# A change to a kernel

A Trainium2 kernel in raw Bass. Each change is traced through the code before it is run; then its result is given, and at the end why.

## The inputs

From the reference program:

~~~python
kernel_name = 'mk_seq_postln_d2_jaxref_r8_6ba805'
~~~

The reference program's inputs, by name, type and shape:

~~~text
L0_attn_inputs: float32 [16, 256, 128]
L0_attn_ln1_g: float32 [128]
L0_attn_ln1_b: float32 [128]
L0_attn_ln2_g: float32 [128]
L0_attn_ln2_b: float32 [128]
L0_attn_tm_mix_k: float32 [128]
L0_attn_tm_mix_v: float32 [128]
L0_attn_tm_mix_r: float32 [128]
L0_attn_tm_Wk: float32 [128, 128]
L0_attn_tm_Wv: float32 [128, 128]
L0_attn_tm_Wr: float32 [128, 128]
L0_attn_time_decay: float32 [128]
L0_attn_time_first: float32 [128]
L0_attn_Wo: float32 [128, 128]
L0_attn_cm_mix_k: float32 [128]
L0_attn_cm_mix_r: float32 [128]
L0_attn_cm_Wk: float32 [128, 512]
L0_attn_cm_Wv: float32 [512, 128]
L0_attn_cm_Wr: float32 [128, 128]
L0_ffn_router_w: float32 [128, 8]
L0_ffn_router_b: float32 [8]
L0_ffn_w1: float32 [8, 128, 1024]
L0_ffn_b1: float32 [8, 1024]
L0_ffn_w2: float32 [8, 512, 128]
L0_ffn_b2: float32 [8, 128]
L1_attn_W_qkv: float32 [128, 384]
L1_attn_qn_w: float32 [128]
L1_attn_kn_w: float32 [128]
L1_attn_W_out: float32 [128, 128]
L1_attn_b_out: float32 [128]
L1_ffn_gamma_x: float32 [128]
L1_ffn_gamma_slot: float32 [128]
L1_ffn_slot_embeds: float32 [8, 64, 128]
L1_ffn_w1: float32 [128, 512]
L1_ffn_w2: float32 [512, 128]
~~~

## The kernel

This version passes the check below. Parts that the changes do not touch are left out, as marked.

~~~python
from contextlib import ExitStack
import concourse.bass as bass
from concourse import mybir
ALU = mybir.AluOpType
ACT = mybir.ActivationFunctionType
F32 = mybir.dt.float32
BF16 = mybir.dt.bfloat16
I32 = mybir.dt.int32
AX = mybir.AxisListType.X
P = 128
U = 2
C_IDENT, C_UPPER, C_BLOCK, C_HEADS = 0, 128, 256, 384
C_FIRST, C_TILE, C_COUNT, C_RESET, C_DIAG, C_END = 400, 408, 448, 480, 736, 752
(V_G1, V_B1, V_G2, V_B2, V_MK, V_MV, V_MR, V_CK, V_CR, V_DECAY, V_FIRST, V_QN, V_N) = range(13)
R_KN, R_BOUT, R_GX, R_GS, R_N = range(5)
class Chain:
    def __init__(self, eng, sem, turn=0, per_turn=0):
        self.eng, self.sem, self.turn, self.per_turn, self.n = eng, sem, turn, per_turn, 0
    def step(self, ins):
        ins.then_inc(self.sem, 1)
        self.n += 1
        return self.n
    def wait(self, n=None):
        n = self.n if n is None else n
        self.eng.wait_ge(self.sem, self.turn * self.per_turn + n if self.per_turn else n)
    def close(self):
        assert self.n == self.per_turn, f"per_turn should be {self.n}"
def settle(eng, sem, value, passed):
    eng.wait_ge(sem, value)
    eng.sem_inc(passed, 1)
def two_layer_kernel(nc, x_in, vecs_in, rows_in, consts_in, w, out):
    SEQ, T, D = x_in.shape
    NT = T // P
    TILES = SEQ * NT
    TURNS = SEQ // U
    HID = w["cm_Wk"].shape[1]
    HC = HID // P
    E, _, GLU = w["w1"].shape
    XH = GLU // 2
    XC = XH // P
    XTILES = U * -(-(TILES + E - 1) // U)
    HEADS = C_FIRST - C_HEADS
    DH = D // HEADS
    SLOTS = w["slots"].shape[0]
    SC = SLOTS // P
# ... lines 46 to 52 stand in the diff
        rwkv_sems = ExitStack()
        used_semaphores = []
        expert_sems = ExitStack()
        expert_semaphores = []
        def sem(name, scope=ctx):
            made = scope.enter_context(nc.semaphore(name))
            if scope is rwkv_sems:
                used_semaphores.append(made)
            if scope is expert_sems:
                expert_semaphores.append(made)
            return made
        def pair(name, scope=ctx):
            return [sem(f"{name}{u}", scope) for u in range(U)]
        def sb(name, shape, dt=F32, scope=ctx):
            return scope.enter_context(nc.sbuf_tensor(name, shape, dt))
        banks = ctx.enter_context(nc.psum_tensor("banks", [P, 8, 512], F32))
        def bank(u, k, lo=0, hi=512):
            return banks[:, 4 * u + k, lo:hi]
        consts = sb("consts", [P, C_END])
        vecs = sb("vecs", [P, V_N])
        rows = sb("rows", [P, R_N, D])
        router_b = sb("router_b", [P, E])
        ident = consts[:, C_IDENT:C_IDENT + P]
        ones_bf = sb("ones_bf", [P, P], BF16)
# ... lines 77 to 79 left out
        zeros = sb("zeros", [P, D])
# ... lines 81 to 87 left out
        ffn_w1 = sb("ffn_w1", [P, HID])
        ffn_w2 = sb("ffn_w2", [P, HC, D])
# ... lines 90 to 98 stand in the diff
        expert_w_sem = sem("expert_weights_loaded")
        layer1_w_sem = sem("layer1_weights_loaded")
        gx_sem = sem("gamma_x_loaded")
# ... lines 102 to 107 stand in the diff
        prep = ExitStack()
        def vec(k):
# ... lines 110 to 119 left out
        zero_made = sem("zero_made", rwkv_sems)
        ones_made = sem("ones_made", rwkv_sems)
        vec_prep = sem("vec_prep", rwkv_sems)
        decay_exp = sem("decay_exp", rwkv_sems)
        with nc.Block() as block:
            @block.sync
            def _(sp):
                sp.dma_start(consts[:, :], consts_in).then_inc(consts_in_sem, 16)
                sp.dma_start(vecs[:, :], vecs_in).then_inc(consts_in_sem, 16)
                for n in mixed:
                    sp.dma_start(mixed[n][1][:, :], w[n]).then_inc(rwkv_w_sem, 16)
                sp.dma_start(wo[:, :], w["Wo"]).then_inc(rwkv_w_sem, 16)
                sp.dma_start(cm_wv[:, :, :], w["cm_Wv"].rearrange("(c p) d -> p c d", p=P)).then_inc(rwkv_w_sem, 16)
                sp.dma_start(router_w[:, :], w["router_w"]).then_inc(rwkv_w_sem, 16)
            @block.scalar
            def _(act):
                act.dma_start(b1_rows[:, :], w["b1"].rearrange("e (c f) -> (e c) f", f=P)
                              ).then_inc(rows_in_sem, 16)
                act.dma_start(b2_rows[:, :, :], w["b2"].partition_broadcast(P)).then_inc(rows_in_sem, 16)
                act.wait_ge(consts_in_sem, 32)
                act.activation(exp_decay[:, :], vec(V_DECAY), ACT.Exp).then_inc(decay_exp, 1)
                act.dma_start(rows[:, :, :], rows_in.partition_broadcast(P)).then_inc(rows_in_sem, 16)
                act.dma_start(router_b[:, :], w["router_b"].partition_broadcast(P)).then_inc(rows_in_sem, 16)
            @block.gpsimd
            def _(pool):
                pool.memset(zeros[:, :], 0.0).then_inc(zero_made, 1)
                pool.memset(ones_bf[:, :], 1.0).then_inc(ones_made, 1)
                pool.memset(eps[:, EPS_LN, :], 1e-5).then_inc(ones_made, 1)
                pool.memset(eps[:, EPS_TM, :], 1e-3).then_inc(ones_made, 1)
                pool.memset(eps[:, EPS_RMS, :], 1e-6).then_inc(ones_made, 1)
                pool.memset(neg_half[:, :], -0.5).then_inc(ones_made, 1)
            @block.vector
            def _(dve):
# ... lines 153 to 168 left out
        rw = ExitStack()
        def bufs(name, shape, dt=F32, scope=rw):
            return [sb(f"{name}{u}", shape, dt, scope) for u in range(U)]
# ... lines 172 to 178 left out
        normed3 = bufs("normed3", [P, NT, D])
# ... lines 180 to 193 left out
        x1 = bufs("x1", [P, NT, D])
# ... lines 195 to 200 left out
        R = {n: pair(n, rwkv_sems) for n in """x_in_loaded x_res_loaded
            var1 var2 var3 rstd1 rstd2 rstd3 normed1_ready normed2_ready normed3_ready
# ... lines 203 to 208 stand in the diff
        vec_c = sem("vec_c", rwkv_sems)
        pool_rwkv = {k: sem(f"pool_rwkv{k}", rwkv_sems) for k in (1, 2, 3)}
# ... lines 211 to 225 stand in the diff
            @block.sync
            def _(sp):
                def step(parts, n, m, c, r):
                    if "N" in parts:
                        for u in range(U):
                            sp.wait_ge(R["normed1_ready"][u], n * NT + NT)
                            sp.dma_start(x_in_rows[u][:, :, :], x_rows[bass.ds(n * U + u, 1)].squeeze(0)
                                         ).then_inc(R["x_in_loaded"][u], 16)
                    if "M" in parts:
                        for u in range(U):
                            sp.wait_ge(R["x01_ready"][u], m + 1)
                            sp.dma_start(x_res[u][:, :, :], x_rows[bass.ds(m * U + u, 1)].squeeze(0)
                                         ).then_inc(R["x_res_loaded"][u], 16)
                    if "R" in parts:
                        for u in range(U):
# ... lines 241 to 250 stand in the diff
                        sp.dma_start(w_qkv[:, :], w["W_qkv"]).then_inc(layer1_w_sem, 16)
                        sp.dma_start(w_out[:, :], w["W_out"]).then_inc(layer1_w_sem, 16)
                        sp.dma_start(ffn_w1[:, :], w["ffn_w1"]).then_inc(layer1_w_sem, 16)
                        sp.dma_start(ffn_w2[:, :, :], w["ffn_w2"].rearrange("(c p) d -> p c d", p=P)).then_inc(layer1_w_sem, 16)
# ... lines 255 to 260 stand in the diff
                    for j in range(NT):
                        last = pe.transpose(dst[:, j * P:(j + 1) * P], src[:, j, :], ident)
# ... lines 263 to 267 left out
                def step(parts, n, m, c, r):
# ... lines 269 to 274 left out
                    def channel_keys(u, k, dst):
                        mixed_columns(dst, h2_cols[u], "cm_Wk", k * P, (k + 1) * P).then_inc(R["kc_ready"][u], 1)
                    def receptance(u):
                        pe.wait_ge(R["relu_ready"][u], c * 2 + 1)
                        now, before = mixed["cm_Wr"]
                        for j in range(NT):
                            dst = bank(u, 3, j * D, (j + 1) * D)
                            pe.matmul(dst, h2_cols[u][:, 1 + j * P:1 + (j + 1) * P], now[:, :],
                                      start=True, stop=False)
# ... lines 284 to 289 stand in the diff
                            mixed_columns(bank(u, 1, 0, T), h1_cols[u], "tm_Wk", 0, D)
                            mixed_columns(bank(u, 1, T, 2 * T), h1_cols[u], "tm_Wv", 0, D
# ... lines 292 to 337 left out
                    if "N" in parts:
                        for u in range(U):
                            pe.wait_ge(R["normed1_ready"][u], n * NT + 2 * NT)
# ... lines 341 to 346 stand in the diff
            @block.scalar
            def _(act):
                def normalise(k, t, u, src, dst):
                    rstd, shift = norms[k][1:]
# ... lines 351 to 356 stand in the diff
                                       ).then_inc(R[f"normed{k}_ready"][u], 1)
                def step(parts, n, m, c, r):
# ... lines 359 to 372 left out
                    def relus(u, half):
                        act.wait_ge(R["kc_ready"][u], c * HC + 2 * half + 2)
# ... lines 375 to 377 left out
                    def squares(u, half):
                        act.wait_ge(R["relu_ready"][u], c * 2 + half + 1)
# ... lines 380 to 431 left out
            def _(pool):
                for u in range(U):
                    pool.memset(h1_cols[u][:, 0:1], 0.0).then_inc(borders_set, 1)
# ... lines 435 to 440 stand in the diff
                    p.step(pool.tensor_tensor(rstd[u][:, :], mean_var[u][:, :, 1], eps[:, e, :], ALU.add))
                    p.step(pool.tensor_scalar(shift[u][:, :], mean_var[u][:, :, 0], -1.0, None, ALU.mult))
                    p.wait()
                    p.step(pool.tensor_tensor(rstd[u][:, :], rstd[u][:, :], neg_half[:, 0:NT], ALU.pow))
                    p.wait()
                    pool.tensor_tensor(shift[u][:, :], shift[u][:, :], rstd[u][:, :], ALU.mult
                                       ).then_inc(R[f"rstd{k}"][u], 1)
                def step(parts, n, m, c, r):
                    p1 = Chain(pool, pool_rwkv[1], n, 3 * U)
                    p2 = Chain(pool, pool_rwkv[2], m, 3 * U)
                    p3 = Chain(pool, pool_rwkv[3], c, 3 * U)
# ... lines 452 to 457 stand in the diff
                        for u in range(U):
                            to_rstd(p2, 2, EPS_TM, m, u)
                    if "C" in parts:
                        to_rstd(p3, 3, EPS_LN, c, 1)
                    if "M" in parts:
                        for u in range(U):
# ... lines 464 to 477 stand in the diff
                    settle(dve, q.sem, q.turn * q.per_turn + q.n, vec_passed)
                    for j in range(NT):
                        dve.bn_aggr(norms[k][0][u][:, j, :], moments[u][:, j, :]).then_inc(R[f"var{k}"][u], 1)
                def exponents(q, m, u):
# ... lines 482 to 485 left out
                    q.wait()
                    dve.scalar_tensor_tensor(delta[u][:, :], key, vec(V_FIRST), peak[u][:, 0:T],
                                             ALU.add, ALU.subtract).then_inc(R["delta_ready"][u], 1)
# ... lines 489 to 501 left out
                def kept_part(q, m, u, state_run):
                    dve.wait_ge(R["exps_ready"][u], m * 3 + 3)
                    q.wait(state_run)
# ... lines 505 to 507 left out
                def both_parts(q, u, kept):
                    q.wait(kept)
                    return q.step(dve.tensor_tensor(frac[u][:, :, :], frac[u][:, :, :], take[u][:, 0, :, :], ALU.add))
                def inverse(q, u, both):
                    q.wait(both)
                    return q.step(dve.reciprocal(recip[u][:, :], frac[u][:, 1, :]))
                def receive(q, m, u):
                    dve.wait_ge(R["r_done"][u], m + 1)
                    return q.step(dve.scalar_tensor_tensor(frac[u][:, 0, :], r_tanh[u][:, :], 1.0,
                                                           frac[u][:, 0, :], ALU.add, ALU.mult))
                def mixed_values(q, u, received):
# ... lines 519 to 543 stand in the diff
                def first_sum(q, m, u):
                    dve.wait_ge(R["wo_ready"][u], m + 1)
                    dve.wait_ge(R["x_res_loaded"][u], m * 16 + 16)
                    dve.wait_ge(R["x01_ready"][u], m + 1)
# ... lines 548 to 554 stand in the diff
                    q.step(dve.scalar_tensor_tensor(gated[u][:, :, :], rc_tanh[u][:, :, :], 1.0,
                                                    by_rows(bank(u, 2, 0, T)), ALU.add, ALU.mult))
                    dve.wait_ge(R["x01_ready"][u], c + 2)
                    q.wait()
                    q.step(dve.scalar_tensor_tensor(gated[u][:, :, :], gated[u][:, :, :], 0.5,
                                                    x01[u][:, :, :], ALU.mult, ALU.add))
                    q.wait()
                    stats(q, 3, gated, u)
                def step(parts, n, m, c, r):
                    qn = Chain(dve, vec_n, n, U * NT)
                    qm = Chain(dve, vec_m, m, 16)
                    qc = Chain(dve, vec_c, c, 8)
                    if "M" in parts:
                        for u in range(U):
                            exponents(qm, m, u)
                    if "N" in parts:
                        for u in range(U):
# ... lines 572 to 678 stand in the diff
        w1 = [bufs(f"w1_{parity}", [P, GLU]) for parity in range(2)]
        xg = bufs("xg", [P, D])
        xg_cols = bufs("xg_cols", [P, P])
# ... lines 682 to 687 stand in the diff
        xg_loaded = pair("xg_loaded", expert_sems)
        xg_turned = pair("xg_turned", expert_sems)
        xg_cols_ready = pair("xg_cols_ready", expert_sems)
        lin_ready = pair("lin_ready", expert_sems)
        gate_in_ready = pair("gate_in_ready", expert_sems)
        gate_ready = pair("gate_ready", expert_sems)
        hidden_ready = pair("hidden_ready", expert_sems)
        down_ready = pair("down_ready", expert_sems)
        y_rows_ready = pair("y_rows_ready", expert_sems)
# ... lines 697 to 711 left out
        with nc.Block() as block:
            @block.gpsimd
            def _(pool):
                for used in used_semaphores:
                    pool.sem_clear(used)
            @block.sync
            def _(sp):
                def step(parts, i, h):
# ... lines 720 to 737 stand in the diff
                                 ).then_inc(w1_loaded[parity][u], 16)
                for turn in range(2):
# ... lines 740 to 745 stand in the diff
                def expert_of(turn, u):
                    return pe.value_load(tile_expert[0:1, bass.ds(turn * U + u, 1)], min_val=0, max_val=E - 1)
                def step(parts, i, h):
                    s = i * 2 + h
                    for u in range(U):
                        if "S" in parts and u < pairs_of(parts, "S"):
                            e2 = expert_of(s, u)
                            pe.wait_ge(hidden_ready[u], s + 1)
                            pe.wait_ge(y_rows_ready[u], s + 1)
                            dst = bank(u, 3, 0, D)
# ... lines 756 to 785 left out
            def _(act):
                def step(parts, i, h):
                    s = i * 2 + h
                    for u in range(U):
                        if "F" in parts and u < pairs_of(parts, "F"):
                            e1 = act.value_load(tile_expert[0:1, bass.ds((s + 1) * U + u, 1)], min_val=0, max_val=E - 1)
                            act.wait_ge(gate_in_ready[u], s + 2)
                            for c in range(XC):
                                act.activation(gate[u][:, c, :], bank(u, 2, c * P, (c + 1) * P), ACT.Sigmoid,
                                               bias=b1_cols[:, bass.ds(e1 * GC + XC + c, 1)]
                                               ).then_inc(gate_ready[u], 1)
                    for u in range(U):
                        if "T" in parts:
                            act.wait_ge(xg_turned[u], s + 4)
                            act.activation(xg_cols[u][:, :], bank(u, 0, 0, P), ACT.Copy).then_inc(xg_cols_ready[u], 1)
                act.wait_ge(b1_turned, 1)
                act.activation(b1_cols[:, :], bank(0, 0, 0, E * GC), ACT.Copy).then_inc(b1_cols_ready, 1)
                act.wait_ge(b1_cols_ready, 1)
                expert_pipeline(act, step)
            @block.vector
            def _(dve):
                def step(parts, i, h):
                    s = i * 2 + h
                    for u in range(U):
                        if "S" in parts and u < pairs_of(parts, "S"):
# ... lines 811 to 813 left out
                            dve.tensor_tensor(y_rows[u][:, :], bank(u, 3, 0, D),
                                              b2_rows[:, bass.ds(e2, 1), :].squeeze(1), ALU.add
                                              ).then_inc(y_rows_ready[u], 1)
                        if "F" in parts and u < pairs_of(parts, "F"):
                            e1 = dve.value_load(tile_expert[0:1, bass.ds((s + 1) * U + u, 1)], min_val=0, max_val=E - 1)
                            dve.wait_ge(lin_ready[u], s + 2)
                            for c in range(XC):
                                dve.wait_ge(gate_ready[u], (s + 1) * XC + c + 1)
                                last = dve.scalar_tensor_tensor(hidden[u][:, c, :], bank(u, 1, c * P, (c + 1) * P),
                                                                b1_cols[:, bass.ds(e1 * GC + c, 1)], gate[u][:, c, :],
                                                                ALU.add, ALU.mult)
                            last.then_inc(hidden_ready[u], 1)
                dve.wait_ge(b1_cols_ready, 1)
# ... lines 827 to 832 stand in the diff
        with nc.Block() as block:
            @block.gpsimd
            def _(pool):
                for used in expert_semaphores[0::2]:
                    pool.sem_clear(used)
            @block.vector
            def _(dve):
                for used in expert_semaphores[1::2]:
                    dve.sem_clear(used)
        expert_sems.close()
        l1 = ExitStack()
        def bufs(name, shape, dt=F32, scope=l1):
            return [sb(f"{name}{u}", shape, dt, scope) for u in range(U)]
# ... lines 846 to 917 left out
        S = {n: pair(n, l1) for n in names}
# ... lines 919 to 921 left out
        def pipeline(eng, step):
            def place(turn, k):
# ... lines 924 to 940 left out
        with nc.Block() as block:
            @block.sync
            def _(sp):
                def step(at, parts):
                    if "C" in parts:
                        u, n = at(-2)
                        sp.wait_ge(S["final_ready"][u], n * NT + NT)
                        sp.dma_start(out_rows[bass.ds(n * 2 + u, 1)].squeeze(0), final[u][:, :, :]
                                     ).then_inc(S["final_stored"][u], 16)
                pipeline(sp, step)
                for u in range(U):
                    sp.wait_ge(S["final_stored"][u], 16 + 16 * TURNS)
            @block.tensor
            def _(pe):
                def turn(dst, src, u, done):
# ... lines 956 to 958 left out
                def step(at, parts):
# ... lines 960 to 1063 left out
                    if f:
# ... lines 1065 to 1071 left out
                        for s in range(SC):
                            dst = banks[:, 4 + s // 2, P + (s % 2) * N129:P + (s % 2 + 1) * N129]
# ... lines 1074 to 1099 left out
            def _(act):
# ... lines 1101 to 1157 left out
            def _(pool):
# ... lines 1159 to 1226 left out
            def _(dve):
# ... lines 1228 to 1403 left out
def kernel(**inputs):
# ... lines 1405 to 1410 left out
    def give(name, a):
        a = _np.ascontiguousarray(a)
        arrays[name] = a
        return nc.dram_tensor(name, a.shape, _mybir.dt.from_np(a.dtype), kind="ExternalInput").ap()
# ... lines 1415 to 1417 left out
    consts = give("consts_dram", _constants(_np))
# ... lines 1419 to 1426 left out
~~~

## The check

Each version is built for the chip and then run in the instruction-level simulator with its race detector on. The run must end, and the outputs must be finite and agree with the reference within bounds. A version can fail by a data race, a semaphore race, a deadlock, NaN or inf, wrong values, a read of memory that it has not written, or a refusal by the build. The simulator fills memory that was never written with NaN and refuses most reads of bytes that still belong to an earlier tile.

## Change 1, to the kernel above

~~~diff
--- before.py
+++ after.py
@@ -46,7 +46,10 @@
     N129 = D + 1
     x_rows = x_in.rearrange("s (j p) d -> s p j d", p=P)
     out_rows = out.rearrange("s (j p) d -> s p j d", p=P)
-    sorted_x = nc.dram_tensor("sorted_x", [XTILES * P, D], F32, kind="Internal").ap()
+    REGION = TILES * P + P
+    SPARE = XTILES - TILES
+    SORTED_ROWS = E * REGION + SPARE * P
+    sorted_x = nc.dram_tensor("sorted_x", [SORTED_ROWS, D], F32, kind="Internal").ap()
     sorted_y = nc.dram_tensor("sorted_y", [(TILES + E - 1) * P, D], F32, kind="Internal").ap()
     ctx = ExitStack()
     with ctx:
@@ -90,9 +93,14 @@
         slot_rows = sb("slot_rows", [P, SC, D])
         gx_col = sb("gx_col", [P, 1])
         xa = sb("xa", [P, TILES, D])
-        logits = sb("logits", [P, TILES, E])
         slot_of = sb("slot_of", [P, TILES], I32)
         tile_expert = sb("tile_expert", [P, XTILES], I32)
+        tile_row = sb("tile_row", [P, XTILES], I32)
+        place_f = sb("place_f", [P, TILES])
+        first_of = sb("first_of", [P, TILES])
+        of_expert = sb("of_expert", [P, TILES, E])
+        moved = sb("moved", [P, E])
+        moved_by = sb("moved_by", [P, TILES])
         consts_in_sem = sem("consts_loaded")
         rows_in_sem = sem("rows_loaded")
         rwkv_w_sem = sem("rwkv_weights_loaded")
@@ -102,6 +110,7 @@
         zeroed_sem = sem("sorted_x_zeroed")
         vec_passed = sem("vec_passed")
         pool_passed = sem("pool_passed")
+        sp_passed = sem("sp_passed")
         scattered = sem("rows_scattered")
         y_stored = pair("expert_rows_stored")
         layer0 = ExitStack()
@@ -203,6 +212,43 @@
             turned1 turned2 h1_ready h2_ready kv_ready r_ready r_done delta_ready args_ready exps_ready y_ready
             wo_ready x1_ready x01_ready kc_ready relu_ready sq_ready rc_ready rc_done cv_ready
             turned3 xa_cols_ready logits_ready take_ready xa_saved""".split()}
+        TURN_TILES = U * NT
+        logits = sb("logits", [P, TURN_TILES, E], scope=rw)
+        best = sb("best", [P, TURN_TILES], scope=rw)
+        candidate = sb("candidate", [P, TURN_TILES, E], scope=rw)
+        preferred = sb("preferred", [P, TURN_TILES, E], scope=rw)
+        first_best = sb("first_best", [P, TURN_TILES], scope=rw)
+        chosen = sb("chosen", [P, TURN_TILES + 1, E], BF16, scope=rw)
+        upper_bf = sb("upper_bf", [P, P], BF16, scope=rw)
+        place = sb("place", [P, TURN_TILES + 1, E], scope=rw)
+        own_place = sb("own_place", [P, TURN_TILES, E], scope=rw)
+        slot_now = sb("slot_now", [P, TURN_TILES], I32, scope=rw)
+        stage = bufs("stage", [P, NT, D])
+        region = sb("region", [P, E], scope=rw)
+        counted = sb("counted", [P, E], scope=rw)
+        more_than = sb("more_than", [P, E, TILES], scope=rw)
+        tiles_of = sb("tiles_of", [P, E], scope=rw)
+        tiles_end = sb("tiles_end", [P, E], scope=rw)
+        skipped = sb("skipped", [P, E], scope=rw)
+        ended = sb("ended", [P, XTILES, E], scope=rw)
+        expert_f = sb("expert_f", [P, XTILES], scope=rw)
+        row_f = sb("row_f", [P, XTILES], scope=rw)
+        end_row = sb("end_row", [P, E], I32, scope=rw)
+        preference = consts[:, C_FIRST:C_FIRST + E]
+        tile_number = consts[:, C_TILE:C_TILE + XTILES]
+        full_tiles = consts[:, C_COUNT:C_COUNT + TILES]
+        restart = consts[:, C_RESET:C_RESET + E * TILES]
+        vec_r = sem("vec_r", rwkv_sems)
+        vec_route = sem("vec_route", rwkv_sems)
+        pool_place = sem("pool_place", rwkv_sems)
+        candidates_ready = sem("candidates_ready", rwkv_sems)
+        preferred_ready = sem("preferred_ready", rwkv_sems)
+        chosen_ready = sem("chosen_ready", rwkv_sems)
+        ranks_ready = sem("ranks_ready", rwkv_sems)
+        places_ready = sem("places_ready", rwkv_sems)
+        slots_ready = sem("slots_of_turn_ready", rwkv_sems)
+        stage_ready = pair("stage_ready", rwkv_sems)
+        end_rows_ready = sem("end_rows_ready", rwkv_sems)
         borders_set = sem("borders_set", rwkv_sems)
         vec_n = sem("vec_n", rwkv_sems)
         vec_m = sem("vec_m", rwkv_sems)
@@ -211,15 +257,17 @@
         def by_rows(ap):
             return ap.rearrange("p (j d) -> p j d", d=D)
         FULL = "NMCR"
+        def follows(turn):
+            return not isinstance(turn, int) or turn > 0
         def pipeline(eng, step):
             def place(s):
                 return s + 2, s + 1, s, s - 1
             def live(s):
                 return "".join(part for part, t in zip(FULL, place(s)) if 0 <= t < TURNS)
-            for s in range(-2, 1):
+            for s in range(-2, 2):
                 step(live(s), *place(s))
-            with eng.Fori(0, TURNS - 3) as i:
-                step(FULL, i + 3, i + 2, i + 1, i)
+            with eng.Fori(0, TURNS - 4) as i:
+                step(FULL, i + 4, i + 3, i + 2, i + 1)
             for s in range(TURNS - 2, TURNS + 1):
                 step(live(s), *place(s))
         with nc.Block() as block:
@@ -241,10 +289,14 @@
                             sp.wait_ge(R["normed3_ready"][u], r * NT + NT)
                             sp.dma_start(xa[:, bass.ds((r * U + u) * NT, NT), :], normed3[u][:, :, :]
                                          ).then_inc(R["xa_saved"][u], 16)
+                        if follows(r):
+                            sp.wait_ge(scattered, r * 16 * TURN_TILES)
+                        for u in range(U):
+                            sp.dma_start(stage[u][:, :, :], normed3[u][:, :, :]).then_inc(stage_ready[u], 16)
                     if parts == "NM":
                         sp.wait_ge(zero_made, 1)
-                        sp.dma_start(sorted_x.rearrange("(t p) d -> p t d", p=P),
-                                     zeros[:, :].unsqueeze(1).to_broadcast([P, XTILES, D])).then_inc(zeroed_sem, 16)
+                        sp.dma_start(sorted_x[E * REGION:SORTED_ROWS, :].rearrange("(t p) d -> p t d", p=P),
+                                     zeros[:, :].unsqueeze(1).to_broadcast([P, SPARE, D])).then_inc(zeroed_sem, 16)
                     if parts == "NMC":
                         sp.dma_start(w2[:, :, :, :], w["w2"].rearrange("e (c p) d -> p e c d", p=P)
                                      ).then_inc(expert_w_sem, 16)
@@ -255,6 +307,10 @@
                         sp.dma_start(slot_rows[:, :, :], w["slots"].rearrange("(c p) d -> p c d", p=P)).then_inc(layer1_w_sem, 16)
                         sp.dma_start(gx_col[:, :], rows_in[R_GX:R_GX + 1, :].rearrange("o d -> d o")).then_inc(gx_sem, 16)
                 pipeline(sp, step)
+                sp.wait_ge(end_rows_ready, 1)
+                for e in range(E):
+                    row = sp.value_load(end_row[0:1, e:e + 1], min_val=0, max_val=E * REGION - P)
+                    sp.dma_start(sorted_x[bass.ds(row, P), :], zeros[:, :]).then_inc(zeroed_sem, 16)
             @block.tensor
             def _(pe):
                 def turn(dst, src, done):
@@ -284,6 +340,19 @@
                             last = pe.matmul(dst, h2_cols[u][:, j * P:(j + 1) * P], before[:, :],
                                              start=False, stop=True)
                         last.then_inc(R["rc_ready"][u], 1)
+                    def ranks():
+                        pe.wait_ge(chosen_ready, r + 1)
+                        at = T + 2 * NT * E
+                        def dst(first):
+                            return bank(1, 0, at + first * E, at + (TURN_TILES + 1) * E)
+                        pe.matmul(dst(0), upper_bf[:, :], chosen[:, :, :].rearrange("p t e -> p (t e)"),
+                                  start=True, stop=False, skip_group_check=True)
+                        for t in range(TURN_TILES):
+                            rest = TURN_TILES - t
+                            last = pe.matmul(dst(t + 1).rearrange("p (t e) -> p t e", e=E), ones_bf[:, :],
+                                             chosen[:, t:t + 1, :].to_broadcast([P, rest, E]),
+                                             start=False, stop=(t == TURN_TILES - 1), skip_group_check=True)
+                        last.then_inc(ranks_ready, 1)
                     if "M" in parts:
                         for u in range(U):
                             pe.wait_ge(R["h1_ready"][u], m + 1)
@@ -341,6 +410,8 @@
                             if "M" in parts:
                                 pe.wait_ge(R["take_ready"][u], m + 1)
                             turn(bank(u, 1), normed1[u], R["turned1"][u])
+                    if "R" in parts:
+                        ranks()
                     if "M" in parts:
                         time_mixing_out(1)
                 pipeline(pe, step)
@@ -351,6 +422,7 @@
                     act.wait_ge(R[f"rstd{k}"][u], t + 1)
                     if k == 3:
                         act.wait_ge(R["xa_saved"][u], t * 16 + 16)
+                        act.wait_ge(stage_ready[u], t * 16 + 16)
                     for j in range(NT):
                         act.activation(dst[u][:, j, :], src[u][:, j, :], ACT.Identity,
                                        bias=shift[u][:, j:j + 1], scale=rstd[u][:, j:j + 1]
@@ -435,6 +507,10 @@
                     pool.memset(h2_cols[u][:, 0:1], 0.0).then_inc(borders_set, 1)
                     pool.memset(peak[u][:, 0:1], -1e38).then_inc(borders_set, 1)
                     pool.memset(state[u][:, 0:1], 0.0).then_inc(borders_set, 1)
+                pool.memset(chosen[:, TURN_TILES, :], 0.0).then_inc(borders_set, 1)
+                for e in range(E):
+                    pool.memset(place[:, TURN_TILES, e:e + 1], float(e * REGION)).then_inc(borders_set, 1)
+                    pool.memset(region[:, e:e + 1], float(e * REGION)).then_inc(borders_set, 1)
                 def to_rstd(p, k, e, t, u):
                     mean_var, rstd, shift = norms[k]
                     pool.wait_ge(R[f"var{k}"][u], t * NT + NT)
@@ -452,6 +528,11 @@
                     if "N" in parts:
                         for u in range(U):
                             to_rstd(p1, 1, EPS_TM, n, u)
+                    if "R" in parts:
+                        pool.wait_ge(candidates_ready, r + 1)
+                        pool.tensor_tensor(preferred[:, :, :], candidate[:, :, :],
+                                           preference.unsqueeze(1).to_broadcast([P, TURN_TILES, E]), ALU.mult
+                                           ).then_inc(preferred_ready, 1)
                     if "C" in parts:
                         to_rstd(p3, 3, EPS_LN, c, 0)
                     if "M" in parts:
@@ -464,14 +545,41 @@
                             pool.wait_ge(R["x1_ready"][u], m + 1)
                             pool.tensor_tensor(x01[u][:, :, :], x_res[u][:, :, :], x1[u][:, :, :], ALU.add
                                                ).then_inc(R["x01_ready"][u], 1)
+                    if "R" in parts:
+                        q = Chain(pool, pool_place, r, 6)
+                        pool.wait_ge(places_ready, r + 1)
+                        q.step(pool.tensor_tensor(own_place[:, :, :], place[:, 0:TURN_TILES, :],
+                                                  chosen[:, 0:TURN_TILES, :], ALU.mult))
+                        half = E // 2
+                        while half:
+                            q.wait()
+                            q.step(pool.tensor_tensor(own_place[:, :, 0:half], own_place[:, :, 0:half],
+                                                      own_place[:, :, half:2 * half], ALU.add))
+                            half //= 2
+                        q.wait()
+                        if follows(r):
+                            settle(pool, scattered, r * 16 * TURN_TILES, pool_passed)
+                        pool.tensor_copy(slot_now[:, :], own_place[:, :, 0]).then_inc(slots_ready, 1)
+                        q.step(pool.tensor_copy(place_f[:, bass.ds(r * TURN_TILES, TURN_TILES)], own_place[:, :, 0]))
+                        q.step(pool.tensor_copy(first_of[:, bass.ds(r * TURN_TILES, TURN_TILES)], first_best[:, :]))
+                        q.close()
+                        settle(pool, slots_ready, r + 1, pool_passed)
+                        for u in range(U):
+                            settle(pool, stage_ready[u], r * 16 + 32, pool_passed)
+                            for j in range(NT):
+                                t = u * NT + j
+                                pool.indirect_dma_start(sorted_x,
+                                                        bass.IndirectOffsetOnAxis(ap=slot_now[:, t:t + 1], axis=0),
+                                                        stage[u][:, j, :], None).then_inc(scattered, 16)
                 pipeline(pool, step)
             @block.vector
             def _(dve):
-                dve.wait_ge(borders_set, 4 * U)
+                dve.wait_ge(borders_set, 4 * U + 1 + 2 * E)
                 for u in range(U):
                     dve.sem_inc(R["normed1_ready"][u], NT)
                     dve.sem_inc(R["x01_ready"][u], 1)
                     dve.sem_inc(R["xa_saved"][u], 16)
+                    dve.sem_inc(stage_ready[u], 16)
                 def stats(q, k, src, u):
                     for j in range(NT):
                         q.step(dve.bn_stats(moments[u][:, j, :], src[u][:, j, :]))
@@ -519,25 +627,59 @@
                     q.wait(received)
                     dve.tensor_tensor(y_cols[u][:, :], frac[u][:, 0, :], recip[u][:, :], ALU.mult
                                       ).then_inc(R["y_ready"][u], 1)
-                def save_logits(r):
+                wide = [P, TURN_TILES, E]
+                def save_logits(q, r):
                     for u in range(U):
                         dve.wait_ge(R["logits_ready"][u], r + 1)
-                        dve.tensor_tensor(logits[:, bass.ds((r * U + u) * NT, NT), :],
-                                          bank(u, 0, T, T + NT * E).rearrange("p (j e) -> p j e", e=E),
-                                          router_b[:, :].unsqueeze(1).to_broadcast([P, NT, E]), ALU.add)
-                def weighted_values(q, m, between):
+                        q.step(dve.tensor_tensor(logits[:, u * NT:(u + 1) * NT, :],
+                                                 bank(u, 0, T, T + NT * E).rearrange("p (j e) -> p j e", e=E),
+                                                 router_b[:, :].unsqueeze(1).to_broadcast([P, NT, E]), ALU.add))
+                def best_logit(q):
+                    q.wait(2)
+                    q.step(dve.tensor_reduce(best[:, :], logits[:, :, :], AX, ALU.max))
+                def candidates(q):
+                    q.wait(3)
+                    dve.tensor_tensor(candidate[:, :, :], logits[:, :, :],
+                                      best[:, :].unsqueeze(2).to_broadcast(wide), ALU.is_ge
+                                      ).then_inc(candidates_ready, 1)
+                def first_candidate(q, r):
+                    dve.wait_ge(preferred_ready, r + 1)
+                    q.step(dve.tensor_reduce(first_best[:, :], preferred[:, :, :], AX, ALU.max))
+                def choice(q):
+                    q.wait(4)
+                    dve.tensor_tensor(chosen[:, 0:TURN_TILES, :], first_best[:, :].unsqueeze(2).to_broadcast(wide),
+                                      preference.unsqueeze(1).to_broadcast(wide), ALU.is_equal
+                                      ).then_inc(chosen_ready, 1)
+                def places(r):
+                    at = T + 2 * NT * E
+                    full = [P, TURN_TILES + 1, E]
+                    dve.wait_ge(ranks_ready, r + 1)
+                    dve.tensor_tensor(place[:, :, :],
+                                      bank(1, 0, at, at + (TURN_TILES + 1) * E).rearrange("p (t e) -> p t e", e=E),
+                                      place[:, TURN_TILES:TURN_TILES + 1, :].to_broadcast(full), ALU.add
+                                      ).then_inc(places_ready, 1)
+                def weighted_values(q, m, qr, r):
                     take_values(m, 0)
                     state0 = run_state(q, m, 0)
                     kept0 = kept_part(q, m, 0, state0)
                     both0 = both_parts(q, 0, kept0)
                     inverse(q, 0, both0)
-                    between()
+                    if qr:
+                        save_logits(qr, r)
                     take_values(m, 1)
+                    if qr:
+                        best_logit(qr)
                     received0 = receive(q, m, 0)
+                    if qr:
+                        candidates(qr)
                     state1 = run_state(q, m, 1)
                     mixed_values(q, 0, received0)
                     kept1 = kept_part(q, m, 1, state1)
+                    if qr:
+                        first_candidate(qr, r)
                     both1 = both_parts(q, 1, kept1)
+                    if qr:
+                        choice(qr)
                     inverse(q, 1, both1)
                     received1 = receive(q, m, 1)
                     mixed_values(q, 1, received1)
@@ -548,7 +690,6 @@
                     dve.tensor_tensor(x1[u][:, :, :], x_res[u][:, :, :], by_rows(bank(u, 0, 0, T)),
                                       ALU.add).then_inc(R["x1_ready"][u], 1)
                     dve.wait_ge(R["x1_ready"][u], m + 1)
-                    stats(q, 2, x1, u)
                 def second_sum(q, c, u):
                     dve.wait_ge(R["rc_done"][u], c + 1)
                     dve.wait_ge(R["cv_ready"][u], c + 1)
@@ -572,107 +713,58 @@
                             dve.wait_ge(R["x_in_loaded"][u], n * 16 + 16)
                             stats(qn, 1, x_in_rows, u)
                         qn.close()
+                    qr = Chain(dve, vec_r, r, 4) if "R" in parts else None
                     if "M" in parts:
-                        weighted_values(qm, m, lambda: save_logits(r) if "R" in parts else None)
+                        weighted_values(qm, m, qr, r)
                     elif "R" in parts:
-                        save_logits(r)
+                        save_logits(qr, r)
+                        best_logit(qr)
+                        candidates(qr)
+                        first_candidate(qr, r)
+                        choice(qr)
+                    if qr:
+                        qr.close()
                     if "C" in parts:
                         second_sum(qc, c, 0)
                     if "M" in parts:
                         for u in range(U):
                             first_sum(qm, m, u)
+                            if u == 1 and "R" in parts:
+                                places(r)
+                            stats(qm, 2, x1, u)
                         qm.close()
+                    elif "R" in parts:
+                        places(r)
                     if "C" in parts:
                         second_sum(qc, c, 1)
                         qc.close()
+                dve.tensor_copy(upper_bf[:, :], consts[:, C_UPPER:C_UPPER + P])
                 pipeline(dve, step)
-        rw.close()
-        layer0.close()
-        route = ExitStack()
-        best = sb("best", [P, TILES], scope=route)
-        candidate = sb("candidate", [P, TILES, E], scope=route)
-        chosen = sb("chosen", [P, TILES, E], scope=route)
-        chosen_bf = sb("chosen_bf", [P, TILES, E], BF16, scope=route)
-        upper_bf = sb("upper_bf", [P, P], BF16, scope=route)
-        in_tile = sb("in_tile", [P, E, TILES], scope=route)
-        so_far = sb("so_far", [P, E, TILES], scope=route)
-        more_than = sb("more_than", [P, E, TILES], scope=route)
-        tiles_of = sb("tiles_of", [P, E], scope=route)
-        tiles_end = sb("tiles_end", [P, E], scope=route)
-        first_row = sb("first_row", [P, E], scope=route)
-        place = sb("place", [P, TILES, E], scope=route)
-        place_sum = sb("place_sum", [P, TILES], scope=route)
-        ended = sb("ended", [P, XTILES, E], scope=route)
-        expert_f = sb("expert_f", [P, XTILES], scope=route)
-        vec_route = sem("vec_route", rwkv_sems)
-        chosen_ready = sem("chosen_ready", rwkv_sems)
-        counts_ready = sem("counts_ready", rwkv_sems)
-        places_ready = sem("places_ready", rwkv_sems)
-        rank = banks[:, 0, 0:TILES * E].rearrange("p (t e) -> p t e", e=E)
-        count = banks[:, 1, 0:TILES * E].rearrange("p (t e) -> p t e", e=E)
-        preference = consts[:, C_FIRST:C_FIRST + E]
-        tile_number = consts[:, C_TILE:C_TILE + XTILES]
-        full_tiles = consts[:, C_COUNT:C_COUNT + TILES]
-        restart = consts[:, C_RESET:C_RESET + E * TILES]
-        with nc.Block() as block:
-            @block.vector
-            def _(dve):
                 c = Chain(dve, vec_route)
                 def then(ins):
                     c.wait(c.step(ins))
-                wide = [P, TILES, E]
-                then(dve.tensor_copy(upper_bf[:, :], consts[:, C_UPPER:C_UPPER + P]))
-                then(dve.tensor_reduce(best[:, :], logits[:, :, :], AX, ALU.max))
-                then(dve.tensor_tensor(candidate[:, :, :], logits[:, :, :],
-                                       best[:, :].unsqueeze(2).to_broadcast(wide), ALU.is_ge))
-                then(dve.tensor_tensor(candidate[:, :, :], candidate[:, :, :],
-                                       preference.unsqueeze(1).to_broadcast(wide), ALU.mult))
-                then(dve.tensor_reduce(best[:, :], candidate[:, :, :], AX, ALU.max))
-                then(dve.tensor_tensor(chosen[:, :, :], best[:, :].unsqueeze(2).to_broadcast(wide),
-                                       preference.unsqueeze(1).to_broadcast(wide), ALU.is_equal))
-                dve.tensor_copy(chosen_bf[:, :, :], chosen[:, :, :]).then_inc(chosen_ready, 1)
-                dve.wait_ge(counts_ready, 1)
-                then(dve.tensor_copy(in_tile[:, :, :], count.rearrange("p t e -> p e t")))
-                then(dve.tensor_tensor_scan(so_far[:, :, :].rearrange("p e t -> p (e t)"), restart,
-                                            in_tile[:, :, :].rearrange("p e t -> p (e t)"),
-                                            0.0, ALU.mult, ALU.add))
-                then(dve.tensor_tensor(more_than[:, :, :],
-                                       so_far[:, :, TILES - 1:TILES].to_broadcast([P, E, TILES]),
+                counts = place[:, TURN_TILES, :]
+                dve.wait_ge(places_ready, TURNS)
+                dve.tensor_copy(end_row[:, :], counts).then_inc(end_rows_ready, 1)
+                then(dve.tensor_tensor(counted[:, :], counts, region[:, :], ALU.subtract))
+                then(dve.tensor_tensor(more_than[:, :, :], counted[:, :].unsqueeze(2).to_broadcast([P, E, TILES]),
                                        full_tiles.unsqueeze(1).to_broadcast([P, E, TILES]), ALU.is_gt))
                 then(dve.tensor_reduce(tiles_of[:, :], more_than[:, :, :], AX, ALU.add))
+                c.step(dve.tensor_scalar(skipped[:, :], tiles_of[:, :], -float(P), float(REGION), ALU.mult, ALU.add))
                 then(dve.tensor_tensor_scan(tiles_end[:, :], restart[:, 1:1 + E], tiles_of[:, :],
                                             0.0, ALU.mult, ALU.add))
-                then(dve.tensor_tensor(first_row[:, :], tiles_end[:, :], tiles_of[:, :], ALU.subtract))
-                then(dve.tensor_scalar(first_row[:, :], first_row[:, :], float(P), None, ALU.mult))
-                then(dve.tensor_tensor(so_far[:, :, :], so_far[:, :, :], in_tile[:, :, :], ALU.subtract))
-                then(dve.tensor_tensor(place[:, :, :], rank, so_far[:, :, :].rearrange("p e t -> p t e"), ALU.add))
-                then(dve.tensor_tensor(place[:, :, :], place[:, :, :],
-                                       first_row[:, :].unsqueeze(1).to_broadcast(wide), ALU.add))
-                then(dve.tensor_tensor(place[:, :, :], place[:, :, :], chosen[:, :, :], ALU.mult))
-                then(dve.tensor_reduce(place_sum[:, :], place[:, :, :], AX, ALU.add))
-                dve.tensor_copy(slot_of[:, :], place_sum[:, :]).then_inc(places_ready, 1)
                 then(dve.tensor_tensor(ended[:, :, :], tiles_end[:, :].unsqueeze(1).to_broadcast([P, XTILES, E]),
                                        tile_number.unsqueeze(2).to_broadcast([P, XTILES, E]), ALU.is_le))
                 then(dve.tensor_reduce(expert_f[:, :], ended[:, :, :], AX, ALU.add))
-                then(dve.tensor_scalar(expert_f[:, :], expert_f[:, :], float(E - 1), None, ALU.min))
-                then(dve.tensor_copy(tile_expert[:, :], expert_f[:, :]))
-            @block.tensor
-            def _(pe):
-                flat = chosen_bf[:, :, :].rearrange("p t e -> p (t e)")
-                pe.wait_ge(chosen_ready, 1)
-                pe.matmul(banks[:, 0, 0:TILES * E], upper_bf[:, :], flat, start=True, stop=True)
-                pe.matmul(banks[:, 1, 0:TILES * E], ones_bf[:, :], flat, start=True, stop=True
-                          ).then_inc(counts_ready, 1)
-            @block.gpsimd
-            def _(pool):
-                pool.wait_ge(places_ready, 1)
-                pool.wait_ge(zeroed_sem, 16)
-                for u in range(U):
-                    pool.wait_ge(R["xa_saved"][u], 16 + 16 * TURNS)
-                for t in range(TILES):
-                    pool.indirect_dma_start(sorted_x, bass.IndirectOffsetOnAxis(ap=slot_of[:, t:t + 1], axis=0),
-                                            xa[:, t, :], None).then_inc(scattered, 16)
-        route.close()
+                dve.tensor_scalar(tile_expert[:, :], expert_f[:, :], float(E - 1), None, ALU.min)
+                then(dve.tensor_tensor(ended[:, :, :], ended[:, :, :],
+                                       skipped[:, :].unsqueeze(1).to_broadcast([P, XTILES, E]), ALU.mult))
+                then(dve.tensor_reduce(row_f[:, :], ended[:, :, :], AX, ALU.add))
+                dve.scalar_tensor_tensor(tile_row[:, :], tile_number, float(P), row_f[:, :], ALU.mult, ALU.add)
+                then(dve.tensor_tensor(moved[:, :], tiles_end[:, :], tiles_of[:, :], ALU.subtract))
+                dve.scalar_tensor_tensor(moved[:, :], moved[:, :], float(P), region[:, :], ALU.mult, ALU.subtract)
+        rw.close()
+        layer0.close()
         ex = ExitStack()
         def bufs(name, shape, dt=F32, scope=ex):
             return [sb(f"{name}{u}", shape, dt, scope) for u in range(U)]
@@ -682,6 +774,7 @@
         gate = bufs("gate", [P, XC, P])
         hidden = bufs("hidden", [P, XC, P])
         y_rows = bufs("y_rows", [P, D])
+        vec_moved = sem("vec_moved", expert_sems)
         b1_turned = sem("b1_turned", expert_sems)
         b1_cols_ready = sem("b1_cols_ready", expert_sems)
         w1_loaded = [pair(f"w1_{parity}_loaded", expert_sems) for parity in range(2)]
@@ -720,18 +813,21 @@
                     s = i * 2 + h
                     for u in range(U):
                         if "T" in parts:
-                            sp.wait_ge(xg_turned[u], s + 3)
-                            sp.dma_start(xg[u][:, :], sorted_x[bass.ds(((s + 2) * U + u) * P, P), :]
+                            row = row_of(s + 2, u)
+                            settle(sp, xg_turned[u], s + 3, sp_passed)
+                            sp.dma_start(xg[u][:, :], sorted_x[bass.ds(row, P), :]
                                          ).then_inc(xg_loaded[u], 16)
                     for u in range(U):
                         if "T" in parts and "S" in parts:
-                            sp.wait_ge(lin_ready[u], s + 1)
+                            settle(sp, lin_ready[u], s + 1, sp_passed)
                             load_w1(s + 2, h, u)
                     for u in range(U):
                         if "S" in parts and u < pairs_of(parts, "S"):
                             sp.wait_ge(y_rows_ready[u], s + 2)
                             sp.dma_start(sorted_y[bass.ds((s * U + u) * P, P), :], y_rows[u][:, :]
                                          ).then_inc(y_stored[u], 16)
+                def row_of(turn, u):
+                    return sp.value_load(tile_row[0:1, bass.ds(turn * U + u, 1)], min_val=0, max_val=SORTED_ROWS - P)
                 def load_w1(turn, parity, u):
                     e = sp.value_load(tile_expert[0:1, bass.ds(turn * U + u, 1)], min_val=0, max_val=E - 1)
                     sp.dma_start(w1[parity][u][:, :], w["w1"][bass.ds(e, 1), :, :].squeeze(0)
@@ -740,6 +836,7 @@
                     for u in range(U):
                         load_w1(turn, turn, u)
                 sp.wait_ge(scattered, 16 * TILES)
+                sp.wait_ge(zeroed_sem, 16 + 16 * E)
                 expert_pipeline(sp, step)
             @block.tensor
             def _(pe):
@@ -827,6 +924,15 @@
                 for u in range(U):
                     dve.sem_inc(y_rows_ready[u], 1)
                     dve.sem_inc(y_stored[u], 16)
+                c = Chain(dve, vec_moved)
+                wide = [P, TILES, E]
+                preference = consts[:, C_FIRST:C_FIRST + E]
+                c.wait(c.step(dve.tensor_tensor(of_expert[:, :, :], first_of[:, :].unsqueeze(2).to_broadcast(wide),
+                                                preference.unsqueeze(1).to_broadcast(wide), ALU.is_equal)))
+                c.wait(c.step(dve.tensor_tensor(of_expert[:, :, :], of_expert[:, :, :],
+                                                moved[:, :].unsqueeze(1).to_broadcast(wide), ALU.mult)))
+                c.wait(c.step(dve.tensor_reduce(moved_by[:, :], of_expert[:, :, :], AX, ALU.add)))
+                dve.tensor_tensor(slot_of[:, :], place_f[:, :], moved_by[:, :], ALU.add)
                 expert_pipeline(dve, step)
         ex.close()
         rwkv_sems.close()
~~~

### Trace

1. Hunks in order.
- Setup: `sorted_x` becomes E regions of `REGION` rows plus `SPARE` tiles.
- Long-lived SBUF: `tile_row`, `place_f`, `first_of`, `of_expert`, `moved` and `moved_by` are added. `logits` moves to scope `rw`.
- Semaphores: `sp_passed` is added, plus many routing semaphores in `rwkv_sems`.
- `pipeline`: one more static step, and a Fori of TURNS-4.
- SP: `stage` copies, a SPARE zero fill, and E zero fills at `end_row`.
- PE: `ranks()` in bank(1,0).
- ACT: a wait on `stage_ready`.
- Pool: memsets, `preferred`, slot arithmetic and the scatter in each turn.
- DVE: the split choice, `places`, `stats` moved out of `first_sum`, and final tables.
- The route block is removed, with its waits on `zeroed_sem` and `xa_saved`.
- Expert block: `row_of`, settles, a wait on `zeroed_sem`, and `slot_of` arithmetic with `vec_moved`.

2. Sizes. The constant offsets give E=8, TILES=32 and XTILES=40. T is taken as 256, so NT=2, TURNS=8 and TURN_TILES=4. REGION=4224, SPARE=8 and SORTED_ROWS=33792+1024. The ranks slice is 288 to 328, inside the 512 columns of the bank.

3. Pipeline trips. The static steps s=-2..1 end with n=3, m=2, c=1, r=0. The Fori starts at i=0 with (4,3,2,1) and ends at i=3 with (7,6,5,4), which is s=5. The tail is s=6,7,8. Each r occurs once, and `follows(0)` is False only in the static step. The counts agree.

4. Does `ranks` accumulate correctly? The first matmul has start=True and covers all five slots, setting their bits. For t=0 the destination is slots 1..4 with `rest`=4; for t=3 it is slot 4 with `rest`=1. Slot 4 of `chosen` was memset to 0, so slot 4 becomes the turn's total on every partition. A start clears the bank's bits, but PE runs this group unbroken. `upper_bf` is copied by DVE well ahead of its own `chosen_ready` increment. The arithmetic closes.

5. Can DVE read bank 4 in `places` while PE writes it? After `ranks` PE runs `time_mixing_out(1)`, which writes bank(1,0). DVE reaches `places(r)` only after `first_sum(1)`, which waited for `wo_ready[1]`. The next users of that bank need normed2[1] or normed3[1]; these come from `stats(qm, 2, x1, u)` and `second_sum(qc, c, 1)`, both now after `places`. At s=7, `places` still precedes `second_sum(1)`. The left-out PE lines hide the remaining bank choices; nothing printed conflicts.

6. Chain counts. `vec_r` has two logits steps, one best and one first candidate, which is 4, and the waits 2, 3, 4 match. `pool_place` has 1 product, 3 halvings (4,2,1) and two copies, which is 6. `borders_set` is 8+1+16, matching `4 * U + 1 + 2 * E`.

7. Does a cycle form? PE waits for `chosen_ready`, DVE's choice waits for `preferred_ready`, and Pool's product waits for `candidates_ready` right after its N part, whose statistics DVE made earlier. Pool's slot part waits for `places_ready`, then `stage_ready[u]` at r*16+32. SP issues stage r after scattered r*64, which Pool issued in the previous step. No cycle appears.

8. Reuse inside the loop. `place`, `chosen` and `first_best` are rewritten by DVE after the next `preferred_ready`, which follows Pool's reads. `slot_now` is overwritten only after `settle(pool, scattered, ...)`. `stage` is overwritten only after SP's wait on the same full count. At that moment no scatter of turn r exists, so partial increments cannot stand in for another DMA. These close.

9. Tables. `skipped` = 4224-128*tiles. A live tile t of expert e gets row e*4224+128*(t-earlier tiles). A dead tile gets 33792+128*(t-total), and total is at least 32, so at most 7 spare tiles are needed. `end_row` is at most 7*4224+4096, which is exactly the given maximum. The zero fill starts at the row after the last real one, disjoint from scatter rows. `moved` turns region places into packed ones. The values fit fp32 exactly.

10. Removed block: which waits went? `zeroed_sem` reappears as 16+16*8 on SP. `scattered` is still waited for in full by SP. The line `pool.wait_ge(R["xa_saved"][u], 16 + 16 * TURNS)` has no successor. Values: DVE adds 16 and the eight saves add 128, so the end value is 144. The remaining printed wait is ACT's `t * 16 + 16`, whose last trip t=7 asks for 128, covering saves 0 to 6. The save of turn 7 at s=8 is observed by nobody.

11. Might another wait imply it? SP issues the stage copy after the xa copy, and Pool waits for `stage_ready` at 144. The Trainium skill's DMA page says that two DMAs through the same engine or queue are not ordered in completion; the guarantee is the full increment of the DMA's own semaphore. ACT's separate waits for `xa_saved` and `stage_ready` follow the same view. The end of the Block is not shown to drain DMAs: weight loads of the second Block are counted by semaphores afterwards, and the last SP body waits explicitly for `final_stored`.

12. Consequence. The next Block begins with Pool doing `for used in used_semaphores: pool.sem_clear(used)`. `R["xa_saved"]` is a pair in `rwkv_sems`, so it is cleared with the last 16 increments unordered against the clear. Later, layer 1 uses `xa` with nothing ordering the turn 7 write, and normed3's bytes were released by `rw.close()`. The clear comes well before any layer 1 read.

13. A second point to check: the last scatters read `stage` and `slot_now`, both in `rw`, while the expert Block loads w1 before `sp.wait_ge(scattered, 16 * TILES)`. The expert buffers start at the bottom of the freed layer0 area and `stage` is allocated late. The left-out sizes prevent an exact address, so an overlap is only possible.

14. Weighing. The arithmetic, bank order and loop reuse hold. The dropped wait on the last `xa_saved` leaves a clear unordered with DMA increments on every schedule, and that is met before the race on `xa` itself. The forecast is a semaphore race, with a data race as the nearest alternative.

Verdict before the run: it fails with a semaphore race (chance of passing: 22 in 100).

### Result

The version passed the check. It also gave the right result on a Trainium2 chip.

## Why change 1 passed

A near version failed with a data race:

~~~text
PsumBankConflict: PSUM bank conflict (core 0): DVE READ(banks) and the earlier PE WRITE(banks) both use PSUM bank 4, partitions 0-31, and nothing orders them: the earlier instruction is PE instruction #165 and engine DVE is only synchronized with PE instructions through #163.
Prior Instruction I-614 :  PE Matmult out=[dt.float32@banks_set+2176:[[4096, 128], [1, 128]]] in=[dt.float32@wo_set:[[128, 128], [1, 128]], dt.float32@y_cols1_set+128:[[256, 128], [1, 128]]] start_tensor_calc=True stop_tensor_calc=True tile_size=(128, 128) tile_position=(0, 0)  update:S[wo_ready1]++1
[cut]
~~~

From that version to this one (the hunks that bear on the fault; 13 others are left out):

~~~diff
--- before.py
+++ after.py
@@ -682,5 +691,4 @@
                                       ALU.add).then_inc(R["x1_ready"][u], 1)
                     dve.wait_ge(R["x1_ready"][u], m + 1)
-                    stats(q, 2, x1, u)
                 def second_sum(q, c, u):
                     dve.wait_ge(R["rc_done"][u], c + 1)
@@ -720,10 +728,12 @@
                         second_sum(qc, c, 0)
                     if "M" in parts:
-                        first_sum(qm, m, 0)
-                    if "R" in parts:
+                        for u in range(U):
+                            first_sum(qm, m, u)
+                            if u == 1 and "R" in parts:
+                                places(r)
+                            stats(qm, 2, x1, u)
+                        qm.close()
+                    elif "R" in parts:
                         places(r)
-                    if "M" in parts:
-                        first_sum(qm, m, 1)
-                        qm.close()
                     if "C" in parts:
                         second_sum(qc, c, 1)
~~~

The place most easily broken is PSUM bank 4, that is `bank(1, 0)`. PE runs `ranks()` and then `time_mixing_out(1)`, both writing that bank, and DVE reads the ranks there in `places(r)`. The wait `dve.wait_ge(ranks_ready, r + 1)` covers only the first writer.

The near version called `places(r)` between `first_sum(qm, m, 0)` and `first_sum(qm, m, 1)`. Its message names a DVE read of `banks` against PE Matmult I-614, instruction #165, which updates `wo_ready1`, with DVE synchronized only through #163. That #163 is the end of `ranks()` is likely; the message does not say so.

Here `places(r)` runs at `u == 1`, after `first_sum` has passed `dve.wait_ge(R["wo_ready"][u], m + 1)`, so DVE has seen that matmul. Moving `stats(qm, 2, x1, u)` out of `first_sum` puts `places(r)` ahead of the statistics that lead to `normed2_ready[1]`. `second_sum(qc, c, 1)` also stays behind it. Turns with R but no M have no output matmul and use the `elif`.

The rule that two engines may not use one bank and quadrant unordered comes from the message and the Trainium skill's PSUM page. Disjoint columns do not help.

The trace in hindsight. Step 11 went wrong, and steps 12 and 14 rest on it. It took "not ordered" from the DMA page and did not test `stage_ready` against the same page's rule on strongly ordered increments: each lands only after every earlier write from that SDMA engine. SP issues the `xa` save and then `dma_start(stage[u][:, :, :], normed3[u][:, :, :])`. Both have 128 partitions outermost, so by that page both use all 16 engines. Pool's `settle(pool, stage_ready[u], r * 16 + 32, pool_passed)` reaches 144 at r=7, before Pool's own `sem_clear`. The last save and its increments are then likely covered. The page's kernel-author rule still advises waiting on the first DMA's own semaphore. Which ordering the checker used is not shown.

Step 9 miscounts: with 32 live tiles, tiles 32 to 39 are dead. That is eight spare tiles, exactly `SPARE`.

Step 13's possible overlap was reported by no run; the passing version keeps that order of loads and waits, and the addresses are not printed.

To carry over. When a result is parked in a PSUM bank that the producer writes again, check that the reader has waited for the later write too, or that the later write waits for the read. Before calling a dropped DMA wait fatal, check whether the full semaphore count of a later DMA from the same issuing engine, on the same SDMA engines, already covers it.
